# Multi-layer graph network with on-chip edge sorting and segment sums

A Trainium2 kernel in raw Bass, and a series of changes to it. Each change is traced through the code, then its result is given.

The kernel runs in phases, and each phase has its own semaphores, SBUF tensors, PSUM tensors if it uses the tensor engine, and one block for each engine that it uses. A histogram phase builds one-hot rows of each edge key's high and low digits in groups of four tiles, and the tensor engine multiplies them into counts in PSUM. A sort then looks up each edge's place from running offsets, and the gpsimd engine scatters the payloads by indirect DMA. The edge phases gather node rows, turn them on the tensor engine, run a segmented scan on the vector engine, turn the sums back and scatter them. `pipelined` issues each stage at a fixed lag in groups, with two-slot buffers and semaphore counts ordering the engines and DMAs.

## The inputs

The reference program's inputs, by name, type and shape:

~~~text
x: float32 [50000, 64]
src: int32 [50000]
dst: int32 [50000]
edge_type_16: int32 [50000]
edge_type_200: int32 [50000]
L0_gnn_W: float32 [64, 64]
L0_gnn_b: float32 [64]
L1_gnn_We_k: float32 [64, 1, 64]
L1_gnn_We_b: float32 [1, 64]
L1_gnn_Ws_k: float32 [64, 64]
L1_gnn_Ws_b: float32 [64]
L1_gnn_Wr_k: float32 [64, 1, 64]
L1_gnn_Wr_b: float32 [1, 64]
L1_gnn_Wa_k: float32 [64, 1]
L1_gnn_Wa_b: float32 [1]
L2_gnn_weight: float32 [16, 64, 64]
L3_gnn_W_node: float32 [64, 64]
L3_gnn_W_rel: float32 [64, 64]
L3_gnn_attvec: float32 [1, 192]
L3_gnn_rel_emb: float32 [200, 64]
~~~

## The kernel

This version passes the check below. Parts that the changes do not touch are left out, as marked.

~~~python
from contextlib import ExitStack
import numpy as np
import concourse.bass as bass
from concourse import mybir
ALU = mybir.AluOpType
ACT = mybir.ActivationFunctionType
AX_X = mybir.AxisListType.X
F32 = mybir.dt.float32
BF16 = mybir.dt.bfloat16
I32 = mybir.dt.int32
P = 128
D = 64
N_NODES = 50000
N_EDGES = 50000
TILES = 392
PAD = TILES * P
PAD_KEY = PAD - 1
G = 4
NG = TILES // G
PAIRS = NG // 2
E = G * P
LO = 256
HI = PAD // LO
HH = HI // 2
QA = TILES // 4
N_REL = 16
RELS = 200
RH = RELS // 2
NEG = -1.0e30
SKIP = 65536
EPS = 1e-5
SRC, DST, T16, T200 = range(4)
J = 28
NCH = TILES // J
# ... lines 35 to 37 left out
def phase(nc, name):
    ctx = ExitStack()
    sems = []
    def clear():
        nc.clear_and_free_semaphores(sems)
        nc.all_engine_barrier()
    ctx.callback(clear)
    def sb(n, shape, dt=F32):
        return ctx.enter_context(nc.sbuf_tensor(f"{name}_{n}", shape, dt))
    def ps(n, shape, dt=F32):
        return ctx.enter_context(nc.psum_tensor(f"{name}_{n}", shape, dt))
    def sem(n):
        sems.append(nc.alloc_semaphore(f"{name}_{n}"))
        return sems[-1]
    return ctx, sb, ps, sem
def linker(eng, sem, base):
# ... lines 54 to 58 left out
    return link
def pipelined(eng, stages):
    def pair(i, begun):
        for s in range(2):
            for stage, lag in stages:
                turn = i + (s - lag) // 2
                if begun or 0 <= turn < PAIRS:
                    stage((s - lag) % 2, turn)
    peeled = 1 - min((0 - lag) // 2 for _, lag in stages)
    for i in range(peeled):
        pair(i, False)
    with eng.Fori(peeled, PAIRS) as i:
        pair(i, True)
    for i in range(PAIRS, PAIRS + peeled - 1):
        pair(i, False)
def again(turn):
    return not (isinstance(turn, int) and turn == 0)
def node_group(table, g):
    return table.rearrange("(p g c) d -> p g (c d)", p=P, c=G)[:, bass.ds(g, 1), :].rearrange("p o f -> p (o f)")
def rows_of(tile):
    return tile.rearrange("p c d -> p (c d)")
def per_node(column, g):
    return column[:, bass.ds(g * G, G)].unsqueeze(2).broadcast_to([P, G, D])
def load_phase(nc, n, edge_fields):
    ctx, sb, ps, sem = phase(nc, "load")
    with ctx:
# ... lines 85 to 101 left out
        def _(pool):
            nc.gpsimd.memset(n.ident[:], 0.0).then_inc(pool_step, 1)
            nc.gpsimd.memset(n.before[:], 1.0).then_inc(pool_step, 1)
            nc.gpsimd.memset(n.lower[:], 1.0).then_inc(pool_step, 1)
            nc.gpsimd.memset(n.ones[:], 1.0).then_inc(consts_made, 1)
            pool.wait_ge(pool_step, 3)
            nc.gpsimd.affine_select(out=n.ident[:], in_=n.ident[:], compare_op=ALU.not_equal, fill=1.0,
                                    base=0, pattern=[[-1, P]], channel_multiplier=1).then_inc(consts_made, 1)
            nc.gpsimd.affine_select(out=n.before[:, E - P:E], in_=n.before[:, E - P:E], compare_op=ALU.is_gt,
                                    fill=0.0, base=0, pattern=[[-1, P]], channel_multiplier=1).then_inc(consts_made, 1)
            nc.gpsimd.affine_select(out=n.lower[:], in_=n.lower[:], compare_op=ALU.is_gt,
                                    fill=0.0, base=0, pattern=[[1, HH]], channel_multiplier=-1).then_inc(consts_made, 1)
            nc.gpsimd.iota(iota_i[:], pattern=[[1, LO]], base=0, channel_multiplier=0).then_inc(consts_made, 1)
            nc.gpsimd.iota(part_i[:], pattern=[[1, 1]], base=0, channel_multiplier=1).then_inc(consts_made, 1)
        @block.sync
        def _(sp):
            sp.wait_ge(pads_set, 2)
            whole = 3 * QA * P
            for f, a in enumerate(edge_fields):
                sp.dma_start(raw[:, f, 0:3, :], a[0:whole].rearrange("(q a c) -> a q c", q=3, c=P)).then_inc(edges_in, 16)
                rows = (N_EDGES - whole) // P
                rest = whole + rows * P
                sp.dma_start(raw[0:rows, f, 3, :], a[whole:rest].rearrange("(a c) -> a c", c=P)).then_inc(edges_in, 16)
                sp.dma_start(raw[rows:rows + 1, f, 3, 0:N_EDGES - rest],
                             a[rest:N_EDGES].rearrange("(a c) -> a c", a=1)).then_inc(edges_in, 16)
        @block.tensor
        def _(pe):
            pe.wait_ge(floats_made, 1)
            pe.wait_ge(consts_made, 6)
            for f in range(4):
                for q in range(4):
                    mm = pe.transpose(turned[:, f, q * QA:(q + 1) * QA], rawf[:, f, q, :], n.ident[0:QA, 0:QA])
                mm.then_inc(fields_turned, 1)
        @block.scalar
        def _(act):
            for f in range(4):
                act.wait_ge(fields_turned, f + 1)
                nc.scalar.copy(n.payload[:, :, f], turned[:, f, 0:TILES]).then_inc(payload_made, 1)
        @block.vector
        def _(dve):
            link = linker(dve, dve_step, 0)
            nc.vector.memset(raw[96:QA, SRC:DST + 1, 3, :], PAD_KEY).then_inc(pads_set, 1)
            nc.vector.memset(raw[96:QA, T16:T200 + 1, 3, :], 0).then_inc(pads_set, 1)
            dve.wait_ge(edges_in, 16 * 12)
            nc.vector.tensor_copy(rawf[:], raw[:]).then_inc(floats_made, 1)
            dve.wait_ge(consts_made, 6)
            link(nc.vector.tensor_copy(n.ident_b[:], n.ident[:]))
            link(nc.vector.tensor_copy(n.iota_lo[:], iota_i[:]))
            link(nc.vector.tensor_copy(n.part[:, 0:1], part_i[:]))
            link(nc.vector.tensor_scalar(n.part[:, 1:2], n.part[:, 0:1], float(RH), None, ALU.add))
            link(nc.vector.tensor_scalar(half[:], n.part[:, 0:1], float(D), None, ALU.is_ge))
            for j in range(N_REL // 2):
                link(nc.vector.tensor_scalar(n.relid[:, j:j + 1], half[:], float(2 * j), None, ALU.add))
            dve.wait_ge(payload_made, 4)
            for k in (SRC, DST):
                link(nc.vector.tensor_scalar(digit_i[:, k, 0, :], n.payload[:, :, k], 8, None, ALU.logical_shift_right))
                link(nc.vector.tensor_scalar(digit_i[:, k, 1, :], n.payload[:, :, k], LO - 1, None, ALU.bitwise_and))
                for d in range(2):
                    link(nc.vector.tensor_copy(n.digit[:, k, d, :], digit_i[:, k, d, :]))
                link(nc.vector.tensor_scalar(n.hi256[:, k, :], n.digit[:, k, 0, :], float(LO), None, ALU.mult))
                link(nc.vector.tensor_copy(n.lo[:, k, :], n.digit[:, k, 1, :]))
                link(nc.vector.tensor_copy(n.keyf[:, k, :], n.payload[:, :, k]))
def one_hots(eng, n, k, g, hot, digit):
    width = HI if digit == 0 else LO
    for c in range(G):
        last = eng.tensor_scalar(hot[:, c, :], n.iota_lo[:, 0:width], n.digit[:, k, digit, bass.ds(g * G + c, 1)],
                                 None, ALU.is_equal)
    return last
def histogram_phase(nc, n, x):
    ctx, sb, ps, sem = phase(nc, "hist")
    with ctx:
        lo_hot = sb("lo_hot", [P, 2, G, LO], BF16)
        hi_hot = sb("hi_hot", [P, 2, G, HI], BF16)
        counts = sb("counts", [HH, 2, 2, LO])
        upto = sb("upto", [HH, 2, 2, LO])
        total = sb("total", [HH, 2, 2])
        excl = sb("excl", [HH, 2, 2, LO])
        hist = [ps(f"hist{k}", [HH, 2, LO]) for k in range(2)]
        offset = ps("offset", [HH, 2, 2])
        zeros = sb("zeros", [P, TILES // 7 * D])
        minus = sb("minus", [1, 4], I32)
        zeros_set = sem("zeros_set")
        filled = sem("filled")
        hots_made = sem("hots_made")
        hots_used = sem("hots_used")
        counts_made = sem("counts_made")
        totals_made = sem("totals_made")
        offsets_made = sem("offsets_made")
        dve_step = sem("dve_step")
        stored = sem("stored")
        block = ctx.enter_context(nc.Block())
        @block.vector
        def _(dve):
            nc.vector.memset(zeros[:], 0.0).then_inc(zeros_set, 1)
            nc.vector.memset(minus[:], -1).then_inc(zeros_set, 1)
            def group(g, first):
                for k in (SRC, DST):
                    if not first:
                        dve.wait_ge(hots_used, 2 * g + k - 1)
                    one_hots(nc.vector, n, k, g, hi_hot[:, k], 0)
                    one_hots(nc.vector, n, k, g, lo_hot[:, k], 1).then_inc(hots_made, 1)
            group(0, True)
            with dve.Fori(1, NG) as g:
                group(g, False)
            dve.wait_ge(hots_used, 2 * NG)
            link = linker(dve, dve_step, 0)
            for k in (SRC, DST):
                nc.vector.tensor_copy(counts[:, k], hist[k][:]).then_inc(counts_made, 1)
            dve.wait_ge(counts_made, 2)
            for k in (SRC, DST):
                for h in range(2):
                    link(nc.vector.tensor_tensor_scan(upto[:, k, h], n.ones[0:HH, 0:LO], counts[:, k, h], 0.0,
# ... lines 214 to 217 left out
            dve.wait_ge(offsets_made, 1)
            for k in (SRC, DST):
                for h in range(2):
                    link(nc.vector.tensor_scalar(n.start[:, k, h], excl[:, k, h], offset[:, k, h:h + 1], None, ALU.add))
        @block.tensor
        def _(pe):
            def group(g, first):
                for k in (SRC, DST):
                    pe.wait_ge(hots_made, 2 * g + k + 1)
                    for t in range(G):
                        for h in range(2):
                            mm = pe.matmul(hist[k][:, h, :], lhsT=hi_hot[:, k, t, h * HH:(h + 1) * HH],
                                           rhs=lo_hot[:, k, t, :], start=first and t == 0 and h == 0,
                                           stop=False, skip_group_check=True)
                    mm.then_inc(hots_used, 1)
            group(0, True)
            with pe.Fori(1, NG) as g:
                group(g, False)
            pe.wait_ge(totals_made, 1)
            for k in (SRC, DST):
                pe.matmul(offset[:, k, 0:1], lhsT=n.lower[0:HH, :], rhs=total[:, k, 0:1], start=True, stop=True)
                pe.matmul(offset[:, k, 1:2], lhsT=n.lower[0:HH, :], rhs=total[:, k, 1:2], start=True, stop=False)
                mm = pe.matmul(offset[:, k, 1:2], lhsT=n.ones[0:HH, 0:HH], rhs=total[:, k, 0:1], start=False, stop=True)
            mm.then_inc(offsets_made, 1)
        @block.sync
        def _(sp):
            split = lambda t: t.rearrange("(p r) d -> p (r d)", p=400)
            sp.dma_start(split(n.xpad[0:N_NODES, :]), split(x)).then_inc(filled, 16)
            sp.wait_ge(zeros_set, 2)
            pad_rows = PAD - N_NODES
            sp.dma_start(n.xpad[N_NODES:PAD, :].rearrange("(p r) d -> p (r d)", r=2),
                         zeros[0:pad_rows // 2, 0:2 * D]).then_inc(filled, 16)
            for table in (n.agg_dst, n.agg_src):
                view = table.rearrange("(p c r) d -> c p (r d)", p=P, c=7)
                for c in range(7):
                    sp.dma_start(view[c], zeros[:]).then_inc(filled, 16)
            for table in (n.sorted_dst, n.sorted_src):
                sp.dma_start(table[0:1, :], minus[:]).then_inc(filled, 16)
                sp.dma_start(table[PAD + 1:PAD + 2, :], minus[:]).then_inc(filled, 16)
            sp.wait_ge(counts_made, 2)
            sp.dma_start(n.degree.rearrange("(h p l) -> p h l", h=2, l=LO), counts[:, DST]).then_inc(stored, 16)
            sp.wait_ge(stored, 16)
            sp.wait_ge(filled, 16 * (2 + 14 + 4))
def sort_parts(nc, n, k, table, sb, ps, sem, deep):
    r = Net()
    slots = 2 if deep else 1
    lo_hot = sb("lo_hot", [P, 2, G, LO], BF16)
    hi_hot = sb("hi_hot", [P, 2, G, HI], BF16)
    hi_turned = sb("hi_turned", [HH, 2, 2 * G, P], BF16)
    free_hi = sb("free_hi", [HH, 2, 2, LO], BF16)
# ... lines 268 to 290 left out
    def vector(dve):
        def hots(s, t):
            g = 2 * t + s
            if again(t):
                dve.wait_ge(updated, g)
            one_hots(nc.vector, n, k, g, lo_hot[:, s], 1)
            one_hots(nc.vector, n, k, g, hi_hot[:, s], 0).then_inc(hots_made, 1)
        def split(s, t):
            g = 2 * t + s
            dve.wait_ge(free_hi_made, g + 1)
            if again(t):
                dve.wait_ge(found_made, g - 1)
            nc.vector.tensor_tensor(free_lo[:, s], running[:], free_hi[:, s], ALU.subtract).then_inc(free_made, 1)
        def places(s, t):
            g = 2 * t + s
            dve.wait_ge(found_made, g + 1)
# ... lines 307 to 310 left out
                                               ALU.mult, ALU.add, base[:, s, c:c + 1])
                last = nc.vector.scalar_tensor_tensor(
                    matched[:, c, 0:(c + 1) * P], keys[s % slots][:, 0:c + 1, :].rearrange("p c e -> p (c e)"),
                    n.keyf[:, k, bass.ds(g * G + c, 1)], n.before[:, (G - 1 - c) * P:E],
                    ALU.is_equal, ALU.mult, accum_out=rank[:, s, c:c + 1])
            last.then_inc(picks_made, 1)
            dve.wait_ge(picks_made, g + 1)
            nc.vector.scalar_tensor_tensor(place[:, s], base[:, s], 1.0, rank[:, s],
                                           ALU.add, ALU.add).then_inc(places_made, 1)
        return [(split, 1), (places, 2), (hots, 0)]
    def tensor(pe):
        def turns(s, t):
            g = 2 * t + s
            pe.wait_ge(hots_made, g + 1)
            if again(t) or s == 1:
                pe.wait_ge(turns_copied, g)
            for c in range(G):
                for h in range(2):
                    mm = pe.transpose(turned[:, 2 * c + h, :], hi_hot[:, s, c, h * HH:(h + 1) * HH], n.ident_b[:])
            mm.then_inc(turns_made, 1)
        def lookups(s, t):
            g = 2 * t + s
            if deep:
# ... lines 334 to 337 left out
            for c in range(G):
                col = bass.ds(g * G + c, 1)
                pe.matmul(keys[s % slots][:, c, :], lhsT=n.hi256[:, k, col].broadcast_to([P, P]), rhs=n.ident_b[:],
                          start=True, stop=False)
                pe.matmul(keys[s % slots][:, c, :], lhsT=n.lo[:, k, col].broadcast_to([P, P]), rhs=n.ident_b[:],
                          start=False, stop=True)
            pe.wait_ge(turns_copied, g + 1)
            pe.wait_ge(free_made, g + 1)
# ... lines 346 to 352 left out
            for c in range(G):
                for h in range(2):
                    mm = pe.matmul(running[:, h, :], lhsT=hi_hot[:, s, c, h * HH:(h + 1) * HH],
                                   rhs=lo_hot[:, s, c, :], start=False, stop=False, skip_group_check=True)
            mm.then_inc(updated, 1)
        for h in range(2):
            mm = pe.matmul(running[:, h, :], lhsT=n.ident[0:HH, 0:HH], rhs=n.start[:, k, h, :],
                           start=(h == 0), stop=False, skip_group_check=True)
        mm.then_inc(updated, 1)
        return [(lookups, 1), (turns, 0)]
    def scalar(act):
        def copies(s, t):
            g = 2 * t + s
            act.wait_ge(turns_made, g + 1)
            if again(t):
                act.wait_ge(found_made, g - 1)
            nc.scalar.copy(hi_turned[:, s], turned[:]).then_inc(turns_copied, 1)
        def free(s, t):
            g = 2 * t + s
            act.wait_ge(updated, g + 1)
            nc.scalar.copy(free_hi[:, s], running[:]).then_inc(free_hi_made, 1)
        def stage(s, t):
            g = 2 * t + s
            if again(t):
                act.wait_ge(scattered[s], 64 * t)
            nc.scalar.copy(moved[:, s], n.payload[:, bass.ds(g * G, G), :]).then_inc(payload_staged, 1)
        return [(free, 1), (copies, 0), (stage, 2)]
    def gpsimd(pool, last_row):
        def scatter(s, t):
            g = 2 * t + s
            pool.wait_ge(places_made, g + 1)
            pool.wait_ge(payload_staged, g + 1)
            pool.sem_inc(scatter_begun, 1)
            for c in range(G):
                pool.indirect_dma_start(out=table, out_offset=bass.IndirectOffsetOnAxis(ap=place[:, s, c:c + 1], axis=0),
                                        in_=moved[:, s, c, :], in_offset=None,
                                        bounds_check=last_row, oob_is_err=False).then_inc(scattered[s], 16)
        return [(scatter, 3)]
    def finish(pool):
        for s in range(2):
            pool.wait_ge(scattered[s], 64 * PAIRS)
    r.vector, r.tensor, r.scalar, r.gpsimd, r.finish = vector, tensor, scalar, gpsimd, finish
    return r
def sort_phase(nc, n):
    ctx, sb, ps, sem = phase(nc, "sort")
    with ctx:
        sort = sort_parts(nc, n, DST, n.sorted_dst, sb, ps, sem, True)
        root = sb("root", [P, TILES])
        xin = sb("xin", [P, 2, G, D])
        y = sb("y", [P, 2, G, D])
        degree_in = sem("degree_in")
        root_made = sem("root_made")
        inv_made = sem("inv_made")
        x_in = [sem(f"x_in{s}") for s in range(2)]
        y_made = sem("y_made")
        y_out = [sem(f"y_out{s}") for s in range(2)]
        block = ctx.enter_context(nc.Block())
        @block.sync
        def _(sp):
            sp.dma_start(n.inv[:], n.degree.rearrange("(p t) -> p t", p=P)).then_inc(degree_in, 16)
            def load(s, t):
                g = 2 * t + s
                if again(t):
                    sp.wait_ge(y_made, g - 1)
                sp.dma_start(rows_of(xin[:, s]), node_group(n.xpad, g)).then_inc(x_in[s], 16)
            def store(s, t):
                g = 2 * t + s
                sp.wait_ge(y_made, g + 1)
                sp.dma_start(node_group(n.y, g), rows_of(y[:, s])).then_inc(y_out[s], 16)
            pipelined(sp, [(load, 0), (store, 2)])
            for s in range(2):
                sp.wait_ge(y_out[s], 16 * PAIRS)
        @block.vector
        def _(dve):
            dve.wait_ge(root_made, 1)
            nc.vector.reciprocal(n.inv[:], root[:]).then_inc(inv_made, 1)
            dve.wait_ge(inv_made, 1)
            def scale(s, t):
                g = 2 * t + s
                dve.wait_ge(x_in[s], 16 * t + 16)
                if again(t):
                    dve.wait_ge(y_out[s], 16 * t)
                nc.vector.tensor_tensor(y[:, s], xin[:, s], per_node(n.inv, g), ALU.mult).then_inc(y_made, 1)
            pipelined(dve, sort.vector(dve) + [(scale, 1)])
        @block.scalar
        def _(act):
            act.wait_ge(degree_in, 16)
            nc.scalar.activation(root[:], n.inv[:], ACT.Sqrt, bias=n.ones[:, 0:1]).then_inc(root_made, 1)
            pipelined(act, sort.scalar(act))
        @block.tensor
        def _(pe):
            pipelined(pe, sort.tensor(pe))
        @block.gpsimd
        def _(pool):
            last_row = pool.to_reg(PAD + 1)
            pipelined(pool, sort.gpsimd(pool, last_row))
            sort.finish(pool)
def edge_phase(nc, n, kind, rows, agg, name):
    A = D + 1
    soft = kind in ("gat", "att")
    ends = 2 if soft else 1
    wide = D if kind == "sum" else P
    order, marks = (n.cols_src, n.marks_src) if kind == "att" else (n.cols_dst, n.marks_dst)
    SRC_COL, KEY_COL = 0, 1
    F = A if soft else D
    LATE = 4 if kind == "rel" else 3
    ctx, sb, ps, sem = phase(nc, name)
    with ctx:
        gcol = sb("gcol", [P, 2, 2, G], I32)
        scol = sb("scol", [P, 2, G], I32)
        mark = sb("mark", [P, 2, 3, G], BF16)
        got = sb("got", [P, 2, G, P if kind in ("sum",) else ends * D])
        feat = sb("feat", [wide, 2, E])
        state = sb("state", [P if kind == "sum" else F, 2, E])
        outs = sb("outs", [P, 2, G, D])
        turned = [ps(f"turned{s}", [P if kind == "sum" else ends * D, G, P]) for s in range(1 if kind == "sum" else 2)]
        turned = turned * (3 - len(turned))
        keep = ps("keep", [F, G, P])
        back = ps("back", [P, G, P if kind == "sum" else A if soft else D])
        if kind == "sum":
            sort = sort_parts(nc, n, SRC, n.sorted_src, sb, ps, sem, False)
            xin = sb("xin", [P, 2, G, D])
            base = sb("own_base", [P, 2, G, D])
            own_in = [sem(f"own_in{s}") for s in range(2)]
            base_step = sem("base_step")
            base_made = sem("base_made")
            base_out = [sem(f"base_out{s}") for s in range(2)]
        if kind != "sum":
            keep_s = sb("keep_s", [F, 2, E])
        if kind in ("rel", "att"):
            types = ps("types", [P, G, P])
            msg = [ps(f"msg{s}", [D, E]) for s in range(2)]
        if kind == "rel":
            masked = sb("masked", [P, 2, N_REL // 2, E])
        if kind == "att":
# ... lines 488 to 547 left out
        def _(sp):
            def gather_cols(s, t):
                g = 2 * t + s
                if again(t):
                    sp.wait_ge(gathered[s], 64 * ends * t)
                sp.dma_start(gcol[:, s], order[:, bass.ds(g, 1), 0:2, :].rearrange("p o f c -> p (o f c)")
                             .rearrange("p (f c) -> p f c", f=2)).then_inc(gcol_in[s], 16)
                if again(t):
                    sp.wait_ge(turns_made, g - 1)
                sp.dma_start(mark[:, s], marks[:, bass.ds(g, 1), :, :].rearrange("p o f c -> p (o f c)")
                             .rearrange("p (f c) -> p f c", f=3)).then_inc(mark_in[s], 16)
            def scatter_cols(s, t):
                g = 2 * t + s
                if again(t):
                    sp.wait_ge(scattered[s], 64 * t)
                sp.dma_start(scol[:, s], order[:, bass.ds(g, 1), 2, :].rearrange("p o c -> p (o c)")).then_inc(scol_in[s], 16)
            def own_rows(s, t):
                g = 2 * t + s
                sp.dma_start(got[:, s, :, D:P], n.y.rearrange("(p g c) d -> p g c d", p=P, c=G)[:, bass.ds(g, 1)]
                             .rearrange("p o c d -> p (o c) d")).then_inc(own_in[s], 16)
                if again(t):
                    sp.wait_ge(base_made, g - 1)
                sp.dma_start(rows_of(xin[:, s]), node_group(n.xpad, g)).then_inc(own_in[s], 16)
            def base_rows(s, t):
                g = 2 * t + s
                sp.wait_ge(base_made, g + 1)
                sp.dma_start(node_group(n.base0, g), rows_of(base[:, s])).then_inc(base_out[s], 16)
            stages = [(gather_cols, 0), (scatter_cols, LATE)]
            if kind == "sum":
                stages = [(gather_cols, 0), (own_rows, 0), (scatter_cols, LATE), (base_rows, 3)]
            pipelined(sp, stages)
            if kind == "sum":
                for s in range(2):
                    sp.wait_ge(base_out[s], 16 * PAIRS)
        @block.gpsimd
        def _(pool):
            last_row = pool.to_reg(PAD - 1)
            def gather(s, t):
                g = 2 * t + s
# ... lines 587 to 590 left out
                for m, col in enumerate((SRC_COL, KEY_COL)[:ends]):
                    for c in range(G):
                        pool.indirect_dma_start(
                            out=got[:, s, c, m * D:(m + 1) * D], out_offset=None, in_=rows,
                            in_offset=bass.IndirectOffsetOnAxis(ap=gcol[:, s, col, c:c + 1], axis=0),
                            bounds_check=last_row, oob_is_err=False).then_inc(gathered[s], 16)
            def scatter(s, t):
                g = 2 * t + s
                pool.wait_ge(scol_in[s], 16 * t + 16)
                pool.wait_ge(outs_made, g + 1)
                pool.sem_inc(pool_begun, 1)
                for c in range(G):
                    pool.indirect_dma_start(
                        out=agg, out_offset=bass.IndirectOffsetOnAxis(ap=scol[:, s, c:c + 1], axis=0),
                        in_=outs[:, s, c, :], in_offset=None,
                        bounds_check=last_row, oob_is_err=False).then_inc(scattered[s], 16)
            if kind == "sum":
                pipelined(pool, [(gather, 0), (scatter, LATE)] + sort.gpsimd(pool, pool.to_reg(PAD + 1)))
                sort.finish(pool)
            else:
                pipelined(pool, [(gather, 0), (scatter, LATE)])
            for s in range(2):
                pool.wait_ge(scattered[s], 64 * PAIRS)
        @block.tensor
        def _(pe):
            def turn(s, t):
                g = 2 * t + s
                pe.wait_ge(gathered[s], 64 * ends * (t + 1))
                pe.wait_ge(mark_in[s], 16 * t + 16)
                if kind == "sum":
                    pe.wait_ge(own_in[s], 32 * (t + 1))
                    if again(t) or s == 1:
                        pe.wait_ge(feat_made, g)
                elif again(t):
                    pe.wait_ge(feat_made, g - 1)
                if again(t) or s == 1:
                    if kind == "sum":
                        pe.wait_ge(scanned, g)
                    else:
                        pe.wait_ge(keep_copied, g)
                m = 1 if soft else 0
                for c in range(G):
                    pe.matmul(keep[:, c, :], lhsT=mark[:, s, m, c:c + 1].broadcast_to([P, F]), rhs=n.ident_b[:],
                              start=True, stop=True)
                if kind in ("rel", "att"):
                    if again(t) or s == 1:
                        pe.wait_ge(picked, g)
                    for c in range(G):
                        pe.matmul(types[:, c, :], lhsT=mark[:, s, 2, c:c + 1].broadcast_to([P, P]),
                                  rhs=n.ident_b[:], start=True, stop=True)
                for c in range(G):
                    mm = pe.transpose(turned[s][:, c, :], got[:, s, c, :], n.ident[:])
# ... lines 643 to 708 left out
        def _(act):
            def copies(s, t):
                g = 2 * t + s
                act.wait_ge(turns_made, g + 1)
                if again(t):
                    act.wait_ge(scanned if kind == "sum" else picked if kind == "rel" else weighted, g - 1)
                    if kind == "gat":
                        act.wait_ge(pre_made, g - 1)
                    if kind == "att":
                        act.wait_ge(msg_made, g - 1)
                if kind == "sum":
                    if again(t):
                        act.wait_ge(back_made, g - 1)
                    nc.scalar.copy(state[D:P, s], flat(turned[s][D:P]))
                if kind == "rel":
                    nc.scalar.copy(feat[D:P, s], flat(turned[s][:]))
                nc.scalar.copy(feat[0:ends * D, s], flat(turned[s][0:ends * D])).then_inc(feat_made, 1)
                if kind != "sum":
                    if again(t):
                        act.wait_ge(scanned, g - 1)
                    nc.scalar.copy(keep_s[:, s], flat(keep[:])).then_inc(keep_copied, 1)
            def raw_scores(s, t):
                g = 2 * t + s
                act.wait_ge(score_in, g + 1)
                if again(t) or s == 1:
                    act.wait_ge(score_made, g)
                nc.scalar.copy(raw_score[:], flat(score_p[:])).then_inc(raw_copied, 1)
            def exps(s, t):
                g = 2 * t + s
                act.wait_ge(drop_made, g + 1)
# ... lines 739 to 747 left out
                    act.wait_ge(logits_made, g - 1)
                nc.scalar.activation(u[:, s], clamped[:, s], ACT.Exp).then_inc(u_made, 1)
            if kind == "sum":
                pipelined(act, sort.scalar(act) + [(copies, 0)])
            elif kind == "rel":
                pipelined(act, [(copies, 0)])
            elif kind == "gat":
                pipelined(act, [(copies, 0), (exps, 1), (exp_z, 0)])
            else:
                pipelined(act, [(copies, 0), (exps, 1), (raw_scores, 0)])
        @block.vector
        def _(dve):
            nc.vector.memset(state[0:F, 1, E - 1:E], 0.0).then_inc(start_set, 1)
            if soft:
                nc.vector.memset(top[:, 1, E:E + 1], 0.0).then_inc(start_set, 1)
            dve.wait_ge(start_set, 2 if soft else 1)
            def scan(s, t):
                g = 2 * t + s
                if again(t):
                    dve.wait_ge(back_made, g - 1)
                if again(t) or s == 1:
                    dve.wait_ge(scanned, g)
                first = state[0:F, 1 - s, E - 1:E]
                if kind == "sum":
                    dve.wait_ge(feat_made, g + 1)
                    ins = nc.vector.tensor_tensor_scan(state[0:F, s], flat(keep[:]), feat[:, s], first, ALU.mult, ALU.add)
                elif kind == "rel":
                    dve.wait_ge(keep_copied, g + 1)
                    dve.wait_ge(msg_made, g + 1)
                    ins = nc.vector.tensor_tensor_scan(state[:, s], keep_s[:, s], msg[s][:], first, ALU.mult, ALU.add)
                else:
                    dve.wait_ge(decay_made, g + 1)
                    dve.wait_ge(weighted, g + 1)
                    ins = nc.vector.tensor_tensor_scan(state[:, s], decay[:, s], weight[:, s], first, ALU.mult, ALU.add)
                ins.then_inc(scanned, 1)
            def finish(s, t):
                g = 2 * t + s
                dve.wait_ge(back_made, g + 1)
# ... lines 786 to 806 left out
            def mask(s, t):
# ... lines 808 to 814 left out
                ins.then_inc(picked, 1)
            def hots(s, t):
                g = 2 * t + s
                dve.wait_ge(turns_made, g + 1)
# ... lines 819 to 822 left out
                ins.then_inc(picked, 1)
            def leaky(s, t):
                g = 2 * t + s
                dve.wait_ge(raw_copied, g + 1)
                if again(t):
                    dve.wait_ge(below_made, g - 1)
                nc.vector.scalar_tensor_tensor(score[:, s], flat(score_p[:]), 0.2, raw_score[:], ALU.mult,
                                               ALU.max).then_inc(score_made, 1)
            def tops(s, t):
                g = 2 * t + s
                link = linker(dve, top_step, 3 * g)
# ... lines 834 to 846 left out
                nc.vector.tensor_tensor(below[:, s], sc, top[:, s, 1:E + 1], ALU.subtract).then_inc(below_made, 1)
            def weigh(s, t):
                g = 2 * t + s
                dve.wait_ge(weight_made, g + 1)
# ... lines 851 to 873 left out
                link(nc.vector.tensor_reduce(logit[:, s], mish[:, s], AX_X, ALU.add))
                nc.vector.tensor_scalar(logit[:, s], logit[:, s], n.wa_b[:, 0:1], None, ALU.add).then_inc(logits_made, 1)
            if kind == "sum":
                pipelined(dve, sort.vector(dve) + [(scan, 0), (finish, 1)])
            elif kind == "rel":
                pipelined(dve, [(mask, 0), (scan, 1), (finish, 2)])
            elif kind == "gat":
                pipelined(dve, [(tops, 1), (clamp, 0), (weigh, 1), (scan, 1), (logits, 0), (finish, 1)])
            else:
                pipelined(dve, [(tops, 1), (hots, 0), (weigh, 1), (scan, 1), (leaky, 0), (finish, 1)])
def order_phase(nc, n, k, table, cols, marks, name):
    ctx, sb, ps, sem = phase(nc, name)
    other, kind = (SRC, T16) if k == DST else (DST, T200)
    with ctx:
        edges = [sb(f"edges{m}", [QA, 4, P, 4], I32) for m in range(3)]
        f = sb("fields", [QA, 6, 4, P])
        near = sb("near", [QA, 3, 4, P])
        turned = ps("turned", [P, 6, 512])
        loaded = sem("loaded")
# ... lines 893 to 897 left out
        def _(sp):
            for m in range(3):
                view = table[m:m + PAD, :].rearrange("(q a c) f -> a q (c f)", q=4, c=P)
                sp.dma_start(edges[m][:].rearrange("a q c f -> a q (c f)"), view).then_inc(loaded, 16)
        @block.vector
        def _(dve):
            link = linker(dve, dve_step, 0)
            dve.wait_ge(loaded, 48)
            for m in range(3):
                link(nc.vector.tensor_copy(near[:, m], edges[m][:, :, :, k]))
            link(nc.vector.tensor_copy(f[:, 0], edges[1][:, :, :, other]))
            link(nc.vector.tensor_copy(f[:, 1], near[:, 1]))
            link(nc.vector.tensor_tensor(f[:, 2], near[:, 1], near[:, 2], ALU.is_equal))
            link(nc.vector.scalar_tensor_tensor(f[:, 2], f[:, 2], float(SKIP), near[:, 1], ALU.mult, ALU.add))
            link(nc.vector.tensor_tensor(f[:, 3], near[:, 1], near[:, 0], ALU.is_equal))
            link(nc.vector.tensor_scalar(f[:, 4], f[:, 3], -NEG, NEG, ALU.mult, ALU.add))
            nc.vector.tensor_copy(f[:, 5], edges[1][:, :, :, kind]).then_inc(fields_made, 1)
        @block.tensor
        def _(pe):
            pe.wait_ge(fields_made, 1)
            for m in range(6):
                for q in range(4):
                    mm = pe.transpose(turned[:, m, q * QA:(q + 1) * QA], f[:, m, q, :], n.ident[0:QA, 0:QA])
                mm.then_inc(turns_made, 1)
        @block.scalar
        def _(act):
            for m in range(6):
                act.wait_ge(turns_made, m + 1)
                to = cols[:, :, m, :] if m < 3 else marks[:, :, m - 3, :]
                nc.scalar.copy(to, turned[:, m, 0:TILES].rearrange("p (g c) -> p g c", c=G))
def weights_phase(nc, n, w):
    ctx, sb, ps, sem = phase(nc, "weights")
    A = D + 1
    with ctx:
# ... lines 932 to 973 left out
        def _(sp):
            with nc.allow_non_contiguous_dma(reason="a few short vectors"):
                for to, of in loads:
                    sp.dma_start(to, of).then_inc(loaded, 16)
            sp.wait_ge(loaded, 16 * len(loads))
        @block.tensor
        def _(pe):
            pe.wait_ge(loaded, 16 * len(loads))
            for m, r in enumerate((0, 1, 3, 5)):
                pe.transpose(turned[:, m, :], raw[:, r, :], n.ident[0:D, 0:D])
            for h in range(2):
                mm = pe.transpose(emb_p[:, h, :], emb[:, h, :], n.ident[0:RH, 0:RH])
            mm.then_inc(turns_made, 1)
            pe.matmul(vec[0:D, 0:1], lhsT=raw[:, 5, :], rhs=col[:, 3:4], start=True, stop=True).then_inc(v3_made, 1)
            pe.wait_ge(turns_copied, 1)
            pe.matmul(prod[0:D, :], lhsT=turned_s[:, 1, :], rhs=raw[:, 2, :], start=True, stop=True)
            pe.matmul(bias[:], lhsT=col[:, 0:1].broadcast_to([D, P]), rhs=raw[:, 2, :], start=True, stop=False)
            for r in range(2):
                pe.matmul(bias[:], lhsT=n.ones[0:1, 0:P], rhs=row[:, r, :], start=False, stop=(r == 1))
            for h in range(2):
                mm = pe.matmul(rel[:, h, :], lhsT=emb_t[:, h, :], rhs=turned_s[:, 3, :], start=True, stop=True)
            mm.then_inc(products_made, 1)
            pe.wait_ge(v3_copied, 1)
            pe.matmul(vec[:, 1:2], lhsT=raw[:, 3:5, :].rearrange("o c i -> o (c i)"), rhs=col[:, 2:3], start=True, stop=True)
            pe.matmul(vec[:, 2:3], lhsT=raw[:, 3:5, :].rearrange("o c i -> o (c i)"), rhs=col[:, 1:2], start=True, stop=True)
            for h in range(2):
                mm = pe.matmul(vec[0:RH, 3 + h:4 + h], lhsT=emb_t[:, h, :], rhs=v3[:], start=True, stop=True)
            mm.then_inc(last_made, 1)
        @block.vector
        def _(dve):
            link = linker(dve, dve_step, 0)
            dve.wait_ge(loaded, 16 * len(loads))
            link(nc.vector.memset(n.edge_w[:, D:A], 0.0))
            link(nc.vector.memset(n.edge_w[D:A, D:A], 1.0))
            link(nc.vector.memset(n.node_w[:], 0.0))
            link(nc.vector.memset(n.w0[:], 0.0))
            dve.wait_ge(turns_made, 1)
            link(nc.vector.tensor_copy(emb_t[:], emb_p[:]))
            link(nc.vector.tensor_copy(n.w0[0:D, 0:D], turned[:, 0, :]))
            link(nc.vector.tensor_copy(n.w0[D:P, D:P], turned[:, 0, :]))
            link(nc.vector.tensor_copy(n.node_w[0:D, :], turned[:, 2, :]))
            nc.vector.tensor_copy(turned_s[:], turned[:]).then_inc(turns_copied, 1)
            dve.wait_ge(v3_made, 1)
            nc.vector.tensor_copy(v3[:], vec[0:D, 0:1]).then_inc(v3_copied, 1)
            dve.wait_ge(products_made, 1)
            link(nc.vector.tensor_copy(n.score_w[0:D, :], prod[0:D, :]))
            link(nc.vector.tensor_copy(n.score_b[:], bias[:]))
            link(nc.vector.tensor_copy(n.rel_rows[:], rel[:]))
            dve.wait_ge(last_made, 1)
            link(nc.vector.tensor_copy(vcat[0:D, :], vec[0:D, 1:2]))
            link(nc.vector.tensor_copy(vcat[D:P, :], vec[D:P, 2:3]))
            link(nc.vector.tensor_copy(ra[:], vec[0:RH, 3:5]))
            link(nc.vector.tensor_copy(n.att_w[:], vcat[:].broadcast_to([P, A])))
            link(nc.vector.tensor_copy(n.att_rel[:], ra[:].unsqueeze(2).broadcast_to([RH, 2, A])))
def norm_phase(nc, n, base, sums, to, scale, rows, name):
    SLOTS = 3
    ctx, sb, ps, sem = phase(nc, name)
    with ctx:
# ... lines 1032 to 1057 left out
        part = N_NODES - (P - 1) * TILES - full * J
        def chunks(stages):
            for step in range(NCH + max(lag for _, lag in stages)):
                for stage, lag in stages:
# ... lines 1062 to 1067 left out
        def _(sp):
            def load(c, s):
                if c >= SLOTS:
                    sp.wait_ge(rows_made, c - SLOTS + 1)
                sp.dma_start(flat(a[:, s]), by_part(base)[:, c, :]).then_inc(rows_in[s], 16)
                sp.dma_start(flat(b[:, s]), by_part(sums)[:, c, :]).then_inc(rows_in[s], 16)
            chunks([(load, 0)])
# ... lines 1075 to 1129 left out
        def _(pool):
            def rescale(c, s):
                pool.wait_ge(rows_in[s], 32 * (c // SLOTS + 1))
                nc.gpsimd.tensor_tensor(b[:, s], b[:, s], spread(scale[:, c * J:(c + 1) * J]), ALU.mult).then_inc(scaled, 1)
            def normalise(c, s):
                pool.wait_ge(inv_made, c + 1)
                if c >= SLOTS:
                    pool.wait_ge(rows_out[s], 16 * stores(c))
                nc.gpsimd.tensor_tensor(o[:, s], a[:, s], spread(inv[:, s]), ALU.mult).then_inc(rows_made, 1)
            chunks([(normalise, 2)] if scale is None else [(rescale, 0), (normalise, 2)])
def build(nc, x, edge_fields, w, out):
    n = Net()
    ctx = ExitStack()
    def dram(name, shape, dt=F32):
        return nc.dram_tensor(name, shape, dt, kind="Internal").ap()
    def sb(name, shape, dt=F32):
        return ctx.enter_context(nc.sbuf_tensor(name, shape, dt))
    with ctx:
# ... lines 1148 to 1180 left out
        with ExitStack() as sorting:
            def sb2(name, shape, dt=F32):
                return sorting.enter_context(nc.sbuf_tensor(name, shape, dt))
# ... lines 1184 to 1206 left out
EDGE_INS = ["src", "dst", "edge_type_16", "edge_type_200"]
WEIGHT_INS = ["L0_gnn_W", "L0_gnn_b", "L1_gnn_We_k", "L1_gnn_We_b", "L1_gnn_Ws_k", "L1_gnn_Ws_b", "L1_gnn_Wr_k",
              "L1_gnn_Wr_b", "L1_gnn_Wa_k", "L1_gnn_Wa_b", "L2_gnn_weight", "L3_gnn_W_node", "L3_gnn_W_rel",
              "L3_gnn_attvec", "L3_gnn_rel_emb"]
def kernel(**inputs):
# ... lines 1212 to 1215 left out
    for name in ["x"] + EDGE_INS + WEIGHT_INS:
        a = np.ascontiguousarray(inputs[name])
        arrays[f"in_{name}"] = a
        aps[name] = nc.dram_tensor(f"in_{name}", a.shape, mybir.dt.from_np(a.dtype), kind="ExternalInput").ap()
    out = nc.dram_tensor("out_x", [N_NODES, D], F32, kind="ExternalOutput").ap()
# ... lines 1221 to 1224 left out
~~~

## The check

Each version is built for the chip and then run in the instruction-level simulator with its race detector on. The run must end, and the outputs must be finite and agree with the reference within bounds. A version can fail by a data race (a PSUM bank conflict among them), a semaphore race, a deadlock, NaN or inf, wrong values, a read of memory that it has not written, or a refusal by the build. The simulator fills memory that was never written with NaN and refuses most reads of bytes that still belong to an earlier tile.

## Change 1, to the kernel above

This one passes the check and is taken as given; some later changes start from it.

~~~diff
--- before.py
+++ after.py
@@ -183,6 +183,7 @@
         zeros_set = sem("zeros_set")
         filled = sem("filled")
         hots_made = sem("hots_made")
+        pool_hots = sem("pool_hots")
         hots_used = sem("hots_used")
         counts_made = sem("counts_made")
         totals_made = sem("totals_made")
@@ -198,7 +199,8 @@
                 for k in (SRC, DST):
                     if not first:
                         dve.wait_ge(hots_used, 2 * g + k - 1)
-                    one_hots(nc.vector, n, k, g, hi_hot[:, k], 0)
+                    if k == DST:
+                        one_hots(nc.vector, n, k, g, hi_hot[:, k], 0)
                     one_hots(nc.vector, n, k, g, lo_hot[:, k], 1).then_inc(hots_made, 1)
             group(0, True)
             with dve.Fori(1, NG) as g:
@@ -224,6 +226,8 @@
             def group(g, first):
                 for k in (SRC, DST):
                     pe.wait_ge(hots_made, 2 * g + k + 1)
+                    if k == SRC:
+                        pe.wait_ge(pool_hots, g + 1)
                     for t in range(G):
                         for h in range(2):
                             mm = pe.matmul(hist[k][:, h, :], lhsT=hi_hot[:, k, t, h * HH:(h + 1) * HH],
@@ -239,6 +243,15 @@
                 pe.matmul(offset[:, k, 1:2], lhsT=n.lower[0:HH, :], rhs=total[:, k, 1:2], start=True, stop=False)
                 mm = pe.matmul(offset[:, k, 1:2], lhsT=n.ones[0:HH, 0:HH], rhs=total[:, k, 0:1], start=False, stop=True)
             mm.then_inc(offsets_made, 1)
+        @block.gpsimd
+        def _(pool):
+            def group(g, first):
+                if not first:
+                    pool.wait_ge(hots_used, 2 * g - 1)
+                one_hots(nc.gpsimd, n, SRC, g, hi_hot[:, SRC], 0).then_inc(pool_hots, 1)
+            group(0, True)
+            with pool.Fori(1, NG) as g:
+                group(g, False)
         @block.sync
         def _(sp):
             split = lambda t: t.rearrange("(p r) d -> p (r d)", p=400)
@@ -317,7 +330,7 @@
             dve.wait_ge(picks_made, g + 1)
             nc.vector.scalar_tensor_tensor(place[:, s], base[:, s], 1.0, rank[:, s],
                                            ALU.add, ALU.add).then_inc(places_made, 1)
-        return [(split, 1), (places, 2), (hots, 0)]
+        return [(split, 1), (hots, 0), (places, 1)]
     def tensor(pe):
         def turns(s, t):
             g = 2 * t + s
@@ -359,7 +372,7 @@
             mm = pe.matmul(running[:, h, :], lhsT=n.ident[0:HH, 0:HH], rhs=n.start[:, k, h, :],
                            start=(h == 0), stop=False, skip_group_check=True)
         mm.then_inc(updated, 1)
-        return [(lookups, 1), (turns, 0)]
+        return [(turns, 0), (lookups, 1)]
     def scalar(act):
         def copies(s, t):
             g = 2 * t + s
@@ -371,12 +384,10 @@
             g = 2 * t + s
             act.wait_ge(updated, g + 1)
             nc.scalar.copy(free_hi[:, s], running[:]).then_inc(free_hi_made, 1)
-        def stage(s, t):
-            g = 2 * t + s
             if again(t):
                 act.wait_ge(scattered[s], 64 * t)
             nc.scalar.copy(moved[:, s], n.payload[:, bass.ds(g * G, G), :]).then_inc(payload_staged, 1)
-        return [(free, 1), (copies, 0), (stage, 2)]
+        return [(free, 1), (copies, 0)]
     def gpsimd(pool, last_row):
         def scatter(s, t):
             g = 2 * t + s
@@ -387,7 +398,7 @@
                 pool.indirect_dma_start(out=table, out_offset=bass.IndirectOffsetOnAxis(ap=place[:, s, c:c + 1], axis=0),
                                         in_=moved[:, s, c, :], in_offset=None,
                                         bounds_check=last_row, oob_is_err=False).then_inc(scattered[s], 16)
-        return [(scatter, 3)]
+        return [(scatter, 2)]
     def finish(pool):
         for s in range(2):
             pool.wait_ge(scattered[s], 64 * PAIRS)
@@ -455,7 +466,7 @@
     order, marks = (n.cols_src, n.marks_src) if kind == "att" else (n.cols_dst, n.marks_dst)
     SRC_COL, KEY_COL = 0, 1
     F = A if soft else D
-    LATE = 4 if kind == "rel" else 3
+    LATE = 3
     ctx, sb, ps, sem = phase(nc, name)
     with ctx:
         gcol = sb("gcol", [P, 2, 2, G], I32)
@@ -754,7 +765,7 @@
             elif kind == "gat":
                 pipelined(act, [(copies, 0), (exps, 1), (exp_z, 0)])
             else:
-                pipelined(act, [(copies, 0), (exps, 1), (raw_scores, 0)])
+                pipelined(act, [(copies, 0), (raw_scores, 0), (exps, 1)])
         @block.vector
         def _(dve):
             nc.vector.memset(state[0:F, 1, E - 1:E], 0.0).then_inc(start_set, 1)
@@ -880,7 +891,7 @@
             elif kind == "gat":
                 pipelined(dve, [(tops, 1), (clamp, 0), (weigh, 1), (scan, 1), (logits, 0), (finish, 1)])
             else:
-                pipelined(dve, [(tops, 1), (hots, 0), (weigh, 1), (scan, 1), (leaky, 0), (finish, 1)])
+                pipelined(dve, [(tops, 1), (hots, 0), (leaky, 0), (weigh, 1), (scan, 1), (finish, 1)])
 def order_phase(nc, n, k, table, cols, marks, name):
     ctx, sb, ps, sem = phase(nc, name)
     other, kind = (SRC, T16) if k == DST else (DST, T200)
~~~

## Change 2, on top of change 1

~~~diff
--- before.py
+++ after.py
@@ -199,8 +199,7 @@
                 for k in (SRC, DST):
                     if not first:
                         dve.wait_ge(hots_used, 2 * g + k - 1)
-                    if k == DST:
-                        one_hots(nc.vector, n, k, g, hi_hot[:, k], 0)
+                    one_hots(nc.vector, n, k, g, hi_hot[:, k], 0)
                     one_hots(nc.vector, n, k, g, lo_hot[:, k], 1).then_inc(hots_made, 1)
             group(0, True)
             with dve.Fori(1, NG) as g:
~~~

The change makes the vector engine build the histogram's high-digit one-hots for SRC as well as DST, while the gpsimd block that builds them for SRC stays. Two things are to be checked: whether the vector and gpsimd writes to `hi_hot[:, SRC]` are ordered against each other, and whether `hots_made`, `pool_hots` and `hots_used` order both writers against the matmuls that read it.

In group 0 both guards `if not first:` are skipped. The vector block's `group` goes straight to `one_hots(nc.vector, n, k, g, hi_hot[:, k], 0)` with k = SRC. The gpsimd block goes straight to `one_hots(nc.gpsimd, n, SRC, g, hi_hot[:, SRC], 0)`. Each issues four writes of 196 columns over the same bytes. Both `group` functions are printed in full: they wait only on `hots_used`, the vector never on `pool_hots` and the pool never on `hots_made`. The architecture page of the Trainium skill says that engines run in parallel and synchronize only through semaphores, so these two sets of writes have no order.

In group g both wait for `hots_used` at 2g - 1, the count that the SRC matmuls of group g - 1 raise. The tensor engine waits for `hots_made` at 2g + 1 and `pool_hots` at g + 1, so both writers are ordered against the matmuls.

Both engines store the same 0/1 values, so the bytes on a chip would agree. The check still refuses two unordered writes, and group 0 already has them.

Verdict: it fails with a data race.

Result: the version failed with a data race.

~~~text
RaceCondition: Single-core race (core 0)
WRITE(hist_hi_hot) without proper synchronization with prior op WRITE(hist_hi_hot) which is Pool instruction #15, but this WRITE is only synchronized with Pool instructions through #14.
Prior Instruction I-440 :  PL TensorScalarPtr out=[dt.bfloat16@hist_hi_hot_set:[[1568, 128], [1, 196]]] in=[dt.bfloat16@iota_lo_set:[[256, 128], [1, 196]], dt.float32@digit_set:[[1568, 128], [1, 1]]] op0=AluOpType.is_equal reverse0=False op1=AluOpType.bypass reverse1=False apply_transpose=False is_tensor_scalar_addr=False is_scalar_tensor_tensor=False is_tensor_tensor_scan=False negate_second_output=False 
[cut]
~~~

## Change 3, on top of change 1

~~~diff
--- before.py
+++ after.py
@@ -765,7 +765,7 @@
             elif kind == "gat":
                 pipelined(act, [(copies, 0), (exps, 1), (exp_z, 0)])
             else:
-                pipelined(act, [(copies, 0), (raw_scores, 0), (exps, 1)])
+                pipelined(act, [(copies, 0), (exps, 1), (raw_scores, 0)])
         @block.vector
         def _(dve):
             nc.vector.memset(state[0:F, 1, E - 1:E], 0.0).then_inc(start_set, 1)
@@ -891,7 +891,7 @@
             elif kind == "gat":
                 pipelined(dve, [(tops, 1), (clamp, 0), (weigh, 1), (scan, 1), (logits, 0), (finish, 1)])
             else:
-                pipelined(dve, [(tops, 1), (hots, 0), (leaky, 0), (weigh, 1), (scan, 1), (finish, 1)])
+                pipelined(dve, [(tops, 1), (hots, 0), (weigh, 1), (scan, 1), (leaky, 0), (finish, 1)])
 def order_phase(nc, n, k, table, cols, marks, name):
     ctx, sb, ps, sem = phase(nc, name)
     other, kind = (SRC, T16) if k == DST else (DST, T200)
~~~

The change puts `raw_scores` after `exps` on the scalar engine and `leaky` after `scan` on the vector engine in the "att" edge phase. Two things are to be checked: whether the waits among `exps`, `raw_scores`, `weigh`, `scan` and `leaky` can all be met in this order, and whether `score_p` and `raw_score` hold each group's values until `leaky` has read them.

At step n the scalar engine runs `copies` for group n, `exps` for n - 1 and `raw_scores` for n. The vector engine runs `tops` n - 1, `hots` n, `weigh` n - 1, `scan` n - 1, `leaky` n. For group n - 1, `exps` waits for `drop_made` at n, `weigh` for `weight_made` at n, and `scan` for `decay_made` and `weighted` at n. These counts concern groups up to n - 1, so none asks for group n's `raw_copied` or `score_made`. `raw_scores` needs `score_made` at n, from `leaky` a step earlier. `leaky` needs `raw_copied` at n + 1, and `below_made` at n - 1 from an earlier `tops`.

`raw_score` is one buffer: its refill for group g waits for `score_made` at g, so `leaky` of g - 1 has read it. `leaky` reads `score_p` only after `raw_copied`, so `score_made` follows both reads. Both lists match the printed kernel's "att" lists letter for letter; `LATE` is 3 for "att" there too, and in `edge_phase` the sort lists enter only with `kind == "sum"`. `score_p` is therefore filled against that same stage order, and the printed kernel passes the check with it.

Verdict: it passes the check.

Result: the version passed the check.

## Change 4, to the kernel above

~~~diff
--- before.py
+++ after.py
@@ -474,6 +474,7 @@
             xin = sb("xin", [P, 2, G, D])
             base = sb("own_base", [P, 2, G, D])
             own_in = [sem(f"own_in{s}") for s in range(2)]
+            x_in = [sem(f"x_in{s}") for s in range(2)]
             base_step = sem("base_step")
             base_made = sem("base_made")
             base_out = [sem(f"base_out{s}") for s in range(2)]
@@ -565,16 +566,18 @@
                 g = 2 * t + s
                 sp.dma_start(got[:, s, :, D:P], n.y.rearrange("(p g c) d -> p g c d", p=P, c=G)[:, bass.ds(g, 1)]
                              .rearrange("p o c d -> p (o c) d")).then_inc(own_in[s], 16)
+            def x_rows(s, t):
+                g = 2 * t + s
                 if again(t):
                     sp.wait_ge(base_made, g - 1)
-                sp.dma_start(rows_of(xin[:, s]), node_group(n.xpad, g)).then_inc(own_in[s], 16)
+                sp.dma_start(rows_of(xin[:, s]), node_group(n.xpad, g)).then_inc(x_in[s], 16)
             def base_rows(s, t):
                 g = 2 * t + s
                 sp.wait_ge(base_made, g + 1)
                 sp.dma_start(node_group(n.base0, g), rows_of(base[:, s])).then_inc(base_out[s], 16)
-            stages = [(gather_cols, 0), (scatter_cols, LATE)]
+            stages = [(scatter_cols, LATE), (gather_cols, 0)]
             if kind == "sum":
-                stages = [(gather_cols, 0), (own_rows, 0), (scatter_cols, LATE), (base_rows, 3)]
+                stages = [(scatter_cols, LATE), (gather_cols, 0), (own_rows, 0), (x_rows, 1), (base_rows, 3)]
             pipelined(sp, stages)
             if kind == "sum":
                 for s in range(2):
@@ -618,7 +621,7 @@
                 pe.wait_ge(gathered[s], 64 * ends * (t + 1))
                 pe.wait_ge(mark_in[s], 16 * t + 16)
                 if kind == "sum":
-                    pe.wait_ge(own_in[s], 32 * (t + 1))
+                    pe.wait_ge(own_in[s], 16 * (t + 1))
                     if again(t) or s == 1:
                         pe.wait_ge(feat_made, g)
                 elif again(t):
~~~

The change moves the `xin` load into a stage `x_rows`, one group later and counted on new `x_in` semaphores, lowers the `own_in` threshold, and lists `scatter_cols` before `gather_cols`. Two things are to be checked: whether the instructions that read `xin` are ordered after its load completes, and whether `scatter_cols`'s wait on `scattered` can be met when it precedes `gather_cols`.

`x_rows` loads `xin[:, s]` and raises `x_in[s]` by 16. This diff creates that name in `edge_phase`, so no untouched line there can wait on it, and no added line does. Before the diff, `own_in[s]` rose by 32 per turn, and `pe.wait_ge(own_in[s], 32 * (t + 1))` put everything behind `turn` after both loads. The threshold is now `16 * (t + 1)`, which counts only the load into `got`. The readers of `xin` are the work counted by `base_made`, as the refill's `sp.wait_ge(base_made, g - 1)` shows. For group 0 they need `x_in[0]` at 16, and nothing before them waits for any count of it. The DMA page of the Trainium skill says only a DMA's full increment shows its data has landed, and completion is not FIFO per issuing engine. Load and read are unordered.

At step n `scatter_cols` serves group n - 3 (n - 4 for "rel") and waits for the four scatters of group n - 5 (n - 6 for "rel"). The gpsimd engine issues those at its step n - 2, without needing `gather_cols` of step n. That wait can be met; the race on `xin` decides.

Verdict: it fails with a data race.

Result: the version failed with a data race.

~~~text
RaceCondition: Single-core race (core 0)
READ(edges0_xin) without proper synchronization with prior op WRITE(edges0_xin) that updates edges0_x_in0 to 16, but this READ only waited on edges0_x_in0 >= 0 since its last clear or decrement (1 increments before that are not counted). The prior op is SDMA packets on HWDGE queue of SP (qSPDynamicHW) engines 0,1,2,3,4,5,6,7,8,9,10,11,12,13,14,15 (#260 on engine 0).
Prior Instruction I-1679 :  SP DMACopy out=[dt.float32@edges0_xin_set:[[512, 128], [1, 256]]] in=[dt.float32@xpad_set:[[25088, 128], [1, 256]]] queue=qSPDynamicHW mode=Copy oob_is_err=True cce_op=AluOpType.bypass single_packet=False ant_dge_precooked=True  update:S[edges0_x_in0]+=16
[cut]
~~~
